# A change to a kernel

A Trainium2 kernel in raw Bass. Each change is traced through the code before it is run; then its result is given, and at the end why.

## The inputs

From the reference program:

~~~python
kernel_name = 'mk_dlrm_tower_d1_rec_r8_303dd6'
~~~

The reference program's inputs, by name, type and shape:

~~~text
dense_ctx: float32 [1024, 16]
ids: int32 [1024, 32]
tbl_0: float32 [12500, 64]
tbl_1: float32 [125000, 64]
tbl_2: float32 [1000, 64]
tbl_3: float32 [12500, 64]
tbl_4: float32 [12500, 64]
tbl_5: float32 [125000, 64]
tbl_6: float32 [12500, 64]
tbl_7: float32 [125000, 64]
tbl_8: float32 [1000, 64]
tbl_9: float32 [1000, 64]
tbl_10: float32 [1000, 64]
tbl_11: float32 [1000, 64]
tbl_12: float32 [1250, 64]
tbl_13: float32 [1000, 64]
tbl_14: float32 [1250, 64]
tbl_15: float32 [12500, 64]
tbl_16: float32 [1250, 64]
tbl_17: float32 [1000, 64]
tbl_18: float32 [12500, 64]
tbl_19: float32 [1250, 64]
tbl_20: float32 [12500, 64]
tbl_21: float32 [12500, 64]
tbl_22: float32 [1250, 64]
tbl_23: float32 [1000, 64]
tbl_24: float32 [1250, 64]
tbl_25: float32 [1250, 64]
tbl_26: float32 [1000, 64]
tbl_27: float32 [1000, 64]
tbl_28: float32 [1000, 64]
tbl_29: float32 [1000, 64]
tbl_30: float32 [1000, 64]
tbl_31: float32 [1000, 64]
W_top1: float32 [512, 512]
b_top1: float32 [512]
W_top2: float32 [512, 256]
b_top2: float32 [256]
W_top3: float32 [256, 1]
L0_rec_kernel: float32 [64, 496, 64]
~~~

## The kernel

This version passes the check below.

~~~python
from contextlib import ExitStack
import numpy as np
import concourse.bass as bass
from concourse import mybir
F32 = mybir.dt.float32
F32R = mybir.dt.float32r
I32 = mybir.dt.int32
ALU = mybir.AluOpType
ACT = mybir.ActivationFunctionType
AX_X = mybir.AxisListType.X
P = 128
FIELDS = 32
EMBED = 64
BATCH = 1024
DENSE = 16
HID1, HID2 = 512, 256
TILES = BATCH // P
PAIRS = FIELDS * (FIELDS - 1) // 2
BANK = 8
FULL = 2 * BANK
GROUP = 4
GROUPS = FIELDS // GROUP
AHEAD = 3
DSLOTS = AHEAD + 1
CHUNK = BANK
CHUNKS = PAIRS // CHUNK
KSLOTS = 4
USLOTS = 3
K_AHEAD = 3
def pair(j, i):
    return j * (j - 1) // 2 + i
def plan_blocks():
    groups = []
    for g in range(GROUPS):
        blocks = []
        for j in range(GROUP * g, GROUP * g + GROUP):
            if j == 0:
                continue
            if j > FULL:
                blocks += [[(j, 0, FULL)], [(j, FULL, j - FULL)]]
            elif blocks and sum(n for _, _, n in blocks[-1]) + j <= FULL:
                blocks[-1].append((j, 0, j))
            else:
                blocks.append([(j, 0, j)])
        groups.append(blocks)
    return groups
GROUP_BLOCKS = plan_blocks()
BLOCKS = [b for g in GROUP_BLOCKS for b in g]
NB = len(BLOCKS)
FIRST = [sum(len(b) for b in GROUP_BLOCKS[:g]) for g in range(GROUPS + 1)]
WIDTH = [sum(n for _, _, n in b) for b in BLOCKS]
START = [sum(WIDTH[:k]) for k in range(NB + 1)]
FULLS = [k for k in range(NB) if WIDTH[k] == FULL]
ON_ACT = set(FULLS[1:13])
NA = len(ON_ACT)
NV = NB - NA
A_INDEX = {k: n for n, k in enumerate(sorted(ON_ACT))}
V_INDEX = {k: n for n, k in enumerate(k for k in range(NB) if k not in ON_ACT)}
assert NB % USLOTS == 0 and NA % 2 == 0 and NV % 2 == 0
MLP_AT = {3: 0, 4: 1, 5: 2, 6: 3}
def chunks_for(k):
    return -(-START[min(k, NB - 1) + 1] // CHUNK)
def turn_block(g):
    return min(FIRST[g] + USLOTS, FIRST[g + 1]) - 1
def build(nc, ids, tables, k_pairs, dense, w1, b1, w2, b2, w3, ident, out):
    with ExitStack() as ctx:
        def sb(name, shape, dt=F32):
            return ctx.enter_context(nc.sbuf_tensor(name, shape, dt))
        def sem(name):
            return ctx.enter_context(nc.semaphore(name))
        k_split = sb("k_split", [P, PAIRS * EMBED], F32R)
        k_raw = sb("k_raw", [EMBED, KSLOTS, CHUNK * EMBED])
        emb = [sb(f"emb{u}", [P, FIELDS * EMBED]) for u in range(2)]
        split_t = sb("split_t", [P, 2, GROUP // 2, 2, P], F32R)
        twice_t = sb("twice_t", [P, DSLOTS, GROUP // 2, 2, 2, P], F32R)
        prod_v = sb("prod_v", [P, 2, FULL * EMBED])
        prod_a = sb("prod_a", [P, 2, FULL * EMBED])
        h0 = [sb(f"h0_{u}", [P, 512]) for u in range(2)]
        h0_t = sb("h0_t", [P, 4, P])
        h1_t = sb("h1_t", [P, 4, P])
        h2_t = sb("h2_t", [P, 2, P])
        y_row = sb("y_row", [1, P])
        w1_sb = sb("w1_sb", [P, 4, HID1])
        w2_sb = sb("w2_sb", [P, 4, HID2])
        w3_sb = sb("w3_sb", [P, 2])
        b1_sb = sb("b1_sb", [P, 4])
        b2_sb = sb("b2_sb", [P, 2])
        id_sb = sb("id_sb", [P, P])
        ids_all = sb("ids_all", [P, TILES, FIELDS], I32)
        ids_now = [sb(f"ids_now{u}", [P, FIELDS], I32) for u in range(2)]
        u_ps = [ctx.enter_context(nc.psum_tensor(f"u_ps{s}", [P, FULL * EMBED], F32)) for s in range(USLOTS)]
        t_ps = ctx.enter_context(nc.psum_tensor("t_ps", [P, 512], F32))[:, 0:GROUP // 2 * P].rearrange(
            "p (m b) -> p m b", b=P)
        mlp_ps = ctx.enter_context(nc.psum_tensor("mlp_ps", [P, 4, P], F32))
        ids_loaded = sem("ids_loaded")
        ids_copied = sem("ids_copied")
        id_loaded = sem("id_loaded")
        weights_loaded = sem("weights_loaded")
        dense_loaded = [sem(f"dense_loaded{u}") for u in range(2)]
        gathered = [[sem(f"gathered{u}_{g}") for g in range(GROUPS)] for u in range(2)]
        k_loaded = [sem(f"k_loaded{s}") for s in range(KSLOTS)]
        k_hi_done = sem("k_hi_done")
        k_lo_done = sem("k_lo_done")
        transposed = sem("transposed")
        hi_done = sem("hi_done")
        lo_done = sem("lo_done")
        doubled = [sem(f"doubled{s}") for s in range(DSLOTS)]
        u_ready = sem("u_ready")
        multiplied = sem("multiplied")
        summed_v = sem("summed_v")
        summed_a = sem("summed_a")
        mlp_mm = sem("mlp_mm")
        mlp_out = sem("mlp_out")
        stored = sem("stored")
        block = ctx.enter_context(nc.Block())
        @block.gpsimd
        def _(pool):
            pool.wait_ge(ids_loaded, 16)
            copies_register = pool.alloc_register("copies")
            def tile(t, u):
                copies = t + 1
                if not isinstance(t, int):
                    pool.reg_mov(copies_register, t + 1)
                    copies = pool.snap(copies_register)
                nc.gpsimd.tensor_copy(ids_now[u][:], ids_all[:, t, :]).then_inc(ids_copied, 1)
                pool.wait_ge(ids_loaded, 16)
                pool.wait_ge(ids_copied, copies)
                for f in range(FIELDS):
                    nc.gpsimd.indirect_dma_start(
                        emb[u][:, f * EMBED:(f + 1) * EMBED], None, tables[f],
                        bass.IndirectOffsetOnAxis(ap=ids_now[u][:, f:f + 1], axis=0),
                    ).then_inc(gathered[u][f // GROUP], 16)
            tile(0, 0)
            tile(1, 1)
            with pool.Fori(1, TILES // 2) as it:
                for u in range(2):
                    t = 2 * it + u
                    pool.wait_ge(multiplied, (t - 1) * NB)
                    tile(t, u)
        @block.sync
        def _(sp):
            sp.dma_start(ids_all[:], ids.rearrange("(t p) f -> p t f", p=P)).then_inc(ids_loaded, 16)
            sp.dma_start(id_sb[:], ident).then_inc(id_loaded, 16)
            def double(t, g):
                sp.wait_ge(lo_done, t * GROUPS + g + 1)
                for parity in range(2):
                    for half in range(2):
                        sp.dma_start(
                            twice_t[half * EMBED:(half + 1) * EMBED, g % DSLOTS, :, parity].bitcast(F32),
                            split_t[parity * EMBED:(parity + 1) * EMBED, g % 2].bitcast(F32),
                        ).then_inc(doubled[g % DSLOTS], 16)
            def load_dense(t, u):
                sp.dma_start(h0[u][:, PAIRS:], dense[bass.ts(t, P), :]).then_inc(dense_loaded[u], 16)
            def tile(t, u, last=False):
                for g in range(GROUPS):
                    if g + AHEAD < GROUPS:
                        double(t, g + AHEAD)
                    elif not last:
                        double(t + 1, g + AHEAD - GROUPS)
                    if g == 1:
                        load_dense(t, u)
            for g in range(AHEAD):
                double(0, g)
            sp.dma_start(w1_sb[:], w1.rearrange("(c p) n -> p c n", p=P)).then_inc(weights_loaded, 16)
            sp.dma_start(w2_sb[:], w2.rearrange("(c p) n -> p c n", p=P)).then_inc(weights_loaded, 16)
            sp.dma_start(w3_sb[:], w3).then_inc(weights_loaded, 16)
            sp.dma_start(b1_sb[:], b1).then_inc(weights_loaded, 16)
            sp.dma_start(b2_sb[:], b2).then_inc(weights_loaded, 16)
            tile(0, 0)
            with sp.Fori(1, TILES - 1, 2) as t1:
                for d in range(2):
                    tile(t1 + d, (1 + d) % 2)
            tile(TILES - 1, (TILES - 1) % 2, last=True)
            sp.wait_ge(stored, 16 * TILES)
        @block.scalar
        def _(act):
            act.sem_inc(mlp_out, 1)
            def load_k(c):
                act.dma_start(
                    k_raw[:, c % KSLOTS], k_pairs[:, c * CHUNK * EMBED:(c + 1) * CHUNK * EMBED],
                ).then_inc(k_loaded[c % KSLOTS], 16)
            k_next = [0]
            def round_k(upto):
                while k_next[0] < min(upto, CHUNKS):
                    c = k_next[0]
                    act.wait_ge(k_loaded[c % KSLOTS], 16 * (c // KSLOTS + 1))
                    nc.scalar.activation(
                        k_split[0:EMBED, c * CHUNK * EMBED:(c + 1) * CHUNK * EMBED], k_raw[:, c % KSLOTS], ACT.Copy,
                    ).then_inc(k_hi_done, 1)
                    if c >= 2 and c - 2 + KSLOTS < CHUNKS:
                        act.wait_ge(k_lo_done, c - 1)
                        load_k(c - 2 + KSLOTS)
                    k_next[0] += 1
            def round_group(t, g, reused=True):
                act.wait_ge(transposed, t * GROUPS + g + 1)
                if reused:
                    before = g - 2 if g >= 2 else g - 2 + GROUPS
                    turn = (t if g >= 2 else t - 1) * (GROUPS // DSLOTS) + before // DSLOTS
                    act.wait_ge(doubled[before % DSLOTS], 64 * (turn + 1))
                nc.scalar.activation(split_t[:, g % 2, :, 0], t_ps, ACT.Copy).then_inc(hi_done, 1)
            def sum_block(t, u, k):
                act.wait_ge(multiplied, t * NB + k + 1)
                s = A_INDEX[k] % 2
                for n in range(WIDTH[k]):
                    product = prod_a[:, s, n * EMBED:(n + 1) * EMBED]
                    last = nc.scalar.activation(product, product, ACT.Copy,
                                                accum_out=h0[u][:, START[k] + n:START[k] + n + 1])
                last.then_inc(summed_a, 1)
            def mlp_step(t, step):
                act.wait_ge(mlp_mm, 4 * t + step + 1)
                if step == 0:
                    last = nc.scalar.activation(h0_t[:], mlp_ps[:], ACT.Copy)
                elif step == 1:
                    for m in range(4):
                        last = nc.scalar.activation(h1_t[:, m], mlp_ps[:, m], ACT.Relu, bias=b1_sb[:, m:m + 1])
                elif step == 2:
                    for m in range(2):
                        last = nc.scalar.activation(h2_t[:, m], mlp_ps[:, m], ACT.Relu, bias=b2_sb[:, m:m + 1])
                else:
                    act.wait_ge(stored, 16 * t)
                    last = nc.scalar.activation(y_row[:], mlp_ps[0:1, 0], ACT.Copy)
                last.then_inc(mlp_out, 1)
                if step == 3:
                    act.wait_ge(mlp_out, 4 * t + 5)
                    act.dma_start(out[:, bass.ts(t, P)], y_row[:]).then_inc(stored, 16)
            def tile(t, u, first=False, last=False):
                for g in range(GROUPS):
                    if first:
                        round_k(chunks_for(FIRST[g] + K_AHEAD))
                    if not first and g in MLP_AT:
                        mlp_step(t - 1, MLP_AT[g])
                    for k in range(FIRST[g], FIRST[g + 1]):
                        if first:
                            round_k(chunks_for(k + K_AHEAD + 1))
                        if k in ON_ACT:
                            sum_block(t, u, k)
                        if k == turn_block(g):
                            if g + AHEAD < GROUPS:
                                round_group(t, g + AHEAD)
                            elif not last:
                                round_group(t + 1, g + AHEAD - GROUPS)
            for c in range(KSLOTS):
                load_k(c)
            round_k(chunks_for(0))
            for g in range(AHEAD):
                round_group(0, g, reused=g >= 2)
            act.wait_ge(weights_loaded, 80)
            tile(0, 0, first=True)
            with act.Fori(1, TILES - 1, 2) as t1:
                for d in range(2):
                    tile(t1 + d, (1 + d) % 2)
            tile(TILES - 1, (TILES - 1) % 2, last=True)
            for step in range(4):
                mlp_step(TILES - 1, step)
        @block.vector
        def _(dve):
            k_next = [0]
            def split_k(upto):
                while k_next[0] < min(upto, CHUNKS):
                    c = k_next[0]
                    cols = slice(c * CHUNK * EMBED, (c + 1) * CHUNK * EMBED)
                    dve.wait_ge(k_hi_done, c + 1)
                    nc.vector.tensor_tensor(k_split[EMBED:P, cols], k_raw[:, c % KSLOTS],
                                            k_split[0:EMBED, cols].bitcast(F32), ALU.subtract).then_inc(k_lo_done, 1)
                    k_next[0] += 1
            def split_group(t, g):
                dve.wait_ge(hi_done, t * GROUPS + g + 1)
                nc.vector.tensor_tensor(split_t[:, g % 2, :, 1], t_ps,
                                        split_t[:, g % 2, :, 0].bitcast(F32), ALU.subtract).then_inc(lo_done, 1)
            def multiply(t, u, k):
                dve.wait_ge(u_ready, t * NB + k + 1)
                if k in ON_ACT:
                    a = A_INDEX[k]
                    if a >= 2 or not isinstance(t, int) or t > 0:
                        dve.wait_ge(summed_a, t * NA + a - 1)
                    product = prod_a[:, a % 2]
                else:
                    v = V_INDEX[k]
                    if v >= 2 or not isinstance(t, int) or t > 0:
                        dve.wait_ge(summed_v, t * NV + v - 1)
                    product = prod_v[:, v % 2]
                at = 0
                for j, i, n in BLOCKS[k]:
                    cols = slice(at * EMBED, (at + n) * EMBED)
                    last = nc.vector.tensor_tensor(product[:, cols], u_ps[k % USLOTS][:, cols],
                                                   emb[u][:, i * EMBED:(i + n) * EMBED], ALU.mult)
                    at += n
                last.then_inc(multiplied, 1)
            def sum_block(t, u, k):
                dve.wait_ge(multiplied, t * NB + k + 1)
                product = prod_v[:, V_INDEX[k] % 2, 0:WIDTH[k] * EMBED]
                nc.vector.tensor_reduce(h0[u][:, START[k]:START[k] + WIDTH[k]],
                                        product.rearrange("p (n e) -> p n e", e=EMBED), AX_X, ALU.add,
                                        ).then_inc(summed_v, 1)
            def tile(t, u, first=False, last=False):
                pending = None
                for g in range(GROUPS):
                    for k in range(FIRST[g], FIRST[g + 1]):
                        if first:
                            split_k(chunks_for(k + K_AHEAD))
                        if k == FIRST[g + 1] - 1:
                            if g + AHEAD < GROUPS:
                                split_group(t, g + AHEAD)
                            elif not last:
                                split_group(t + 1, g + AHEAD - GROUPS)
                        multiply(t, u, k)
                        if pending is not None:
                            sum_block(t, u, pending)
                            pending = None
                        if k not in ON_ACT:
                            pending = k
                if pending is not None:
                    sum_block(t, u, pending)
            split_k(chunks_for(0))
            for g in range(AHEAD):
                split_group(0, g)
            tile(0, 0, first=True)
            with dve.Fori(1, TILES - 1, 2) as t1:
                for d in range(2):
                    tile(t1 + d, (1 + d) % 2)
            tile(TILES - 1, (TILES - 1) % 2, last=True)
        @block.tensor
        def _(pe):
            def transpose_group(t, g, u):
                turn = (t // 2 if isinstance(t, int) else (t - u) // 2) + 1
                pe.wait_ge(gathered[u][g], 16 * GROUP * turn)
                if g > 0 or not isinstance(t, int) or t > 0:
                    pe.wait_ge(lo_done, t * GROUPS + g)
                for m in range(GROUP // 2):
                    f = GROUP * g + 2 * m
                    last = nc.tensor.transpose(t_ps[:, m], emb[u][:, f * EMBED:(f + 2) * EMBED], id_sb[:])
                last.then_inc(transposed, 1)
            def block_u(t, k):
                if k >= USLOTS or not isinstance(t, int) or t > 0:
                    pe.wait_ge(multiplied, t * NB + k + 1 - USLOTS)
                at = 0
                for j, i, n in BLOCKS[k]:
                    slot = j // GROUP % DSLOTS
                    done = 0
                    while done < n:
                        m = min(n - done, BANK - (at + done) % BANK)
                        dst = u_ps[k % USLOTS][:, (at + done) * EMBED:(at + done + m) * EMBED]
                        src = k_split[:, (pair(j, i) + done) * EMBED:(pair(j, i) + done + m) * EMBED]
                        for part in range(2):
                            last = nc.tensor.matmul(dst, twice_t[:, slot, j % GROUP // 2, j % 2, part], src,
                                                    start=(part == 0), stop=(part == 1))
                        done += m
                    at += n
                last.then_inc(u_ready, 1)
            def mlp_step(t, u, step):
                pe.wait_ge(mlp_out, 4 * t + step + 1)
                if step == 0:
                    pe.wait_ge(summed_v, (t + 1) * NV)
                    pe.wait_ge(summed_a, (t + 1) * NA)
                    turn = (t // 2 if isinstance(t, int) else (t - u) // 2) + 1
                    pe.wait_ge(dense_loaded[u], 16 * turn)
                    for c in range(4):
                        last = nc.tensor.transpose(mlp_ps[:, c], h0[u][:, c * P:(c + 1) * P], id_sb[:])
                elif step == 1:
                    for m in range(4):
                        for c in range(4):
                            last = nc.tensor.matmul(mlp_ps[:, m], w1_sb[:, c, m * P:(m + 1) * P], h0_t[:, c],
                                                    start=(c == 0), stop=(c == 3))
                elif step == 2:
                    for m in range(2):
                        for c in range(4):
                            last = nc.tensor.matmul(mlp_ps[:, m], w2_sb[:, c, m * P:(m + 1) * P], h1_t[:, c],
                                                    start=(c == 0), stop=(c == 3))
                else:
                    for c in range(2):
                        last = nc.tensor.matmul(mlp_ps[0:1, 0], w3_sb[:, c:c + 1], h2_t[:, c],
                                                start=(c == 0), stop=(c == 1))
                last.then_inc(mlp_mm, 1)
            def tile(t, u, first=False, last=False):
                for g in range(GROUPS):
                    if not first and g in MLP_AT:
                        mlp_step(t - 1, 1 - u, MLP_AT[g])
                    pe.wait_ge(doubled[g % DSLOTS], 64 * (t * (GROUPS // DSLOTS) + g // DSLOTS + 1))
                    for k in range(FIRST[g], FIRST[g + 1]):
                        if first:
                            pe.wait_ge(k_lo_done, chunks_for(k))
                        block_u(t, k)
                        if k == turn_block(g):
                            if g + AHEAD < GROUPS:
                                transpose_group(t, g + AHEAD, u)
                            elif not last:
                                transpose_group(t + 1, g + AHEAD - GROUPS, 1 - u)
            pe.wait_ge(id_loaded, 16)
            for g in range(AHEAD):
                transpose_group(0, g, 0)
            pe.wait_ge(weights_loaded, 80)
            tile(0, 0, first=True)
            with pe.Fori(1, TILES - 1, 2) as t1:
                for d in range(2):
                    tile(t1 + d, (1 + d) % 2)
            tile(TILES - 1, (TILES - 1) % 2, last=True)
            for step in range(4):
                mlp_step(TILES - 1, (TILES - 1) % 2, step)
def by_partition(v):
    return np.ascontiguousarray(np.asarray(v).reshape(-1, P).T)
def kernel(**inputs):
    import concourse.bacc as bacc
    from concourse.bass_utils import run_bass_kernel_spmd
    order = [i * (2 * FIELDS - i - 1) // 2 + j - i - 1 for j in range(FIELDS) for i in range(j)]
    w1 = np.asarray(inputs["W_top1"])
    k = np.asarray(inputs["L0_rec_kernel"])
    arrays = {
        "ids": np.asarray(inputs["ids"]),
        "k_pairs": np.ascontiguousarray(k[:, order, :]).reshape(EMBED, PAIRS * EMBED),
        "dense": np.asarray(inputs["dense_ctx"]),
        "w1": np.concatenate([w1[:PAIRS][order], w1[PAIRS:]], axis=0),
        "b1": by_partition(inputs["b_top1"]),
        "w2": np.asarray(inputs["W_top2"]),
        "b2": by_partition(inputs["b_top2"]),
        "w3": by_partition(inputs["W_top3"]),
        "ident": np.eye(P, dtype=np.float32),
    }
    for f in range(FIELDS):
        arrays[f"tbl_{f}"] = np.asarray(inputs[f"tbl_{f}"])
    nc = bacc.Bacc("TRN2", target_bir_lowering=False, num_devices=1)
    ap = {n: nc.dram_tensor(n, a.shape, mybir.dt.from_np(a.dtype), kind="ExternalInput").ap()
          for n, a in arrays.items()}
    out = nc.dram_tensor("out", (1, BATCH), F32, kind="ExternalOutput").ap()
    build(nc, ap["ids"], [ap[f"tbl_{f}"] for f in range(FIELDS)], ap["k_pairs"], ap["dense"],
          ap["w1"], ap["b1"], ap["w2"], ap["b2"], ap["w3"], ap["ident"], out)
    r = run_bass_kernel_spmd(nc, [arrays], core_ids=[0])
    return r.results[0]["out"].reshape(BATCH, 1)
~~~

## The check

Each version is built for the chip and then run in the instruction-level simulator with its race detector on. The run must end, and the outputs must be finite and agree with the reference within bounds. A version can fail by a data race, a semaphore race, a deadlock, NaN or inf, wrong values, a read of memory that it has not written, or a refusal by the build. The simulator fills memory that was never written with NaN and refuses most reads of bytes that still belong to an earlier tile.

## Change 1, to the kernel above

~~~diff
--- before.py
+++ after.py
@@ -37,7 +37,8 @@
             if j == 0:
                 continue
             if j > FULL:
-                blocks += [[(j, 0, FULL)], [(j, FULL, j - FULL)]]
+                n = BANK if j - BANK <= FULL else FULL
+                blocks += [[(j, 0, n)], [(j, n, j - n)]]
             elif blocks and sum(n for _, _, n in blocks[-1]) + j <= FULL:
                 blocks[-1].append((j, 0, j))
             else:
@@ -50,13 +51,12 @@
 FIRST = [sum(len(b) for b in GROUP_BLOCKS[:g]) for g in range(GROUPS + 1)]
 WIDTH = [sum(n for _, _, n in b) for b in BLOCKS]
 START = [sum(WIDTH[:k]) for k in range(NB + 1)]
-FULLS = [k for k in range(NB) if WIDTH[k] == FULL]
-ON_ACT = set(FULLS[1:13])
-NA = len(ON_ACT)
-NV = NB - NA
-A_INDEX = {k: n for n, k in enumerate(sorted(ON_ACT))}
-V_INDEX = {k: n for n, k in enumerate(k for k in range(NB) if k not in ON_ACT)}
-assert NB % USLOTS == 0 and NA % 2 == 0 and NV % 2 == 0
+PSLOTS = 4
+ACT_SHARE = 0.40
+ON_ACT = [round(w * ACT_SHARE) for w in WIDTH]
+assert NB % USLOTS == 0 and 2 * NB % PSLOTS == 0
+def product_slot(u, k):
+    return (u * NB + k) % PSLOTS
 MLP_AT = {3: 0, 4: 1, 5: 2, 6: 3}
 def chunks_for(k):
     return -(-START[min(k, NB - 1) + 1] // CHUNK)
@@ -73,8 +73,7 @@
         emb = [sb(f"emb{u}", [P, FIELDS * EMBED]) for u in range(2)]
         split_t = sb("split_t", [P, 2, GROUP // 2, 2, P], F32R)
         twice_t = sb("twice_t", [P, DSLOTS, GROUP // 2, 2, 2, P], F32R)
-        prod_v = sb("prod_v", [P, 2, FULL * EMBED])
-        prod_a = sb("prod_a", [P, 2, FULL * EMBED])
+        prod = sb("prod", [P, PSLOTS, FULL * EMBED])
         h0 = [sb(f"h0_{u}", [P, 512]) for u in range(2)]
         h0_t = sb("h0_t", [P, 4, P])
         h1_t = sb("h1_t", [P, 4, P])
@@ -200,9 +199,8 @@
                 nc.scalar.activation(split_t[:, g % 2, :, 0], t_ps, ACT.Copy).then_inc(hi_done, 1)
             def sum_block(t, u, k):
                 act.wait_ge(multiplied, t * NB + k + 1)
-                s = A_INDEX[k] % 2
-                for n in range(WIDTH[k]):
-                    product = prod_a[:, s, n * EMBED:(n + 1) * EMBED]
+                for n in range(ON_ACT[k]):
+                    product = prod[:, product_slot(u, k), n * EMBED:(n + 1) * EMBED]
                     last = nc.scalar.activation(product, product, ACT.Copy,
                                                 accum_out=h0[u][:, START[k] + n:START[k] + n + 1])
                 last.then_inc(summed_a, 1)
@@ -232,8 +230,7 @@
                     for k in range(FIRST[g], FIRST[g + 1]):
                         if first:
                             round_k(chunks_for(k + K_AHEAD + 1))
-                        if k in ON_ACT:
-                            sum_block(t, u, k)
+                        sum_block(t, u, k)
                         if k == turn_block(g):
                             if g + AHEAD < GROUPS:
                                 round_group(t, g + AHEAD)
@@ -269,16 +266,10 @@
                                         split_t[:, g % 2, :, 0].bitcast(F32), ALU.subtract).then_inc(lo_done, 1)
             def multiply(t, u, k):
                 dve.wait_ge(u_ready, t * NB + k + 1)
-                if k in ON_ACT:
-                    a = A_INDEX[k]
-                    if a >= 2 or not isinstance(t, int) or t > 0:
-                        dve.wait_ge(summed_a, t * NA + a - 1)
-                    product = prod_a[:, a % 2]
-                else:
-                    v = V_INDEX[k]
-                    if v >= 2 or not isinstance(t, int) or t > 0:
-                        dve.wait_ge(summed_v, t * NV + v - 1)
-                    product = prod_v[:, v % 2]
+                if k >= PSLOTS or not isinstance(t, int) or t > 0:
+                    dve.wait_ge(summed_a, t * NB + k + 1 - PSLOTS)
+                    dve.wait_ge(summed_v, t * NB + k + 1 - PSLOTS)
+                product = prod[:, product_slot(u, k)]
                 at = 0
                 for j, i, n in BLOCKS[k]:
                     cols = slice(at * EMBED, (at + n) * EMBED)
@@ -288,12 +279,11 @@
                 last.then_inc(multiplied, 1)
             def sum_block(t, u, k):
                 dve.wait_ge(multiplied, t * NB + k + 1)
-                product = prod_v[:, V_INDEX[k] % 2, 0:WIDTH[k] * EMBED]
-                nc.vector.tensor_reduce(h0[u][:, START[k]:START[k] + WIDTH[k]],
+                product = prod[:, product_slot(u, k), ON_ACT[k] * EMBED:WIDTH[k] * EMBED]
+                nc.vector.tensor_reduce(h0[u][:, START[k] + ON_ACT[k]:START[k + 1]],
                                         product.rearrange("p (n e) -> p n e", e=EMBED), AX_X, ALU.add,
                                         ).then_inc(summed_v, 1)
             def tile(t, u, first=False, last=False):
-                pending = None
                 for g in range(GROUPS):
                     for k in range(FIRST[g], FIRST[g + 1]):
                         if first:
@@ -304,13 +294,9 @@
                             elif not last:
                                 split_group(t + 1, g + AHEAD - GROUPS)
                         multiply(t, u, k)
-                        if pending is not None:
-                            sum_block(t, u, pending)
-                            pending = None
-                        if k not in ON_ACT:
-                            pending = k
-                if pending is not None:
-                    sum_block(t, u, pending)
+                        if k > 0:
+                            sum_block(t, u, k - 1)
+                sum_block(t, u, NB - 1)
             split_k(chunks_for(0))
             for g in range(AHEAD):
                 split_group(0, g)
@@ -350,8 +336,8 @@
             def mlp_step(t, u, step):
                 pe.wait_ge(mlp_out, 4 * t + step + 1)
                 if step == 0:
-                    pe.wait_ge(summed_v, (t + 1) * NV)
-                    pe.wait_ge(summed_a, (t + 1) * NA)
+                    pe.wait_ge(summed_v, (t + 1) * NB)
+                    pe.wait_ge(summed_a, (t + 1) * NB)
                     turn = (t // 2 if isinstance(t, int) else (t - u) // 2) + 1
                     pe.wait_ge(dense_loaded[u], 16 * turn)
                     for c in range(4):
~~~

### Trace

**Step 1. The diff, hunk by hunk.**
- `plan_blocks`: for `j > FULL` the split point becomes `n = BANK if j - BANK <= FULL else FULL`. It alters WIDTH, START and the `u_ps` shapes used.
- Constants: `FULLS`, `NA`, `NV`, `A_INDEX` and `V_INDEX` go. `PSLOTS = 4`, `ON_ACT` (now a list of counts) and `product_slot` arrive.
- SBUF: `prod_v` and `prod_a` (2 slots each) become `prod` (4 slots).
- ACT `sum_block`: sums the first `ON_ACT[k]` columns of every block and increments `summed_a`.
- ACT `tile`: `sum_block` is called for every k.
- DVE `multiply`: waits on `summed_a` and `summed_v` at `t * NB + k + 1 - PSLOTS`.
- DVE `sum_block`: reduces columns from `ON_ACT[k]` to `WIDTH[k]`.
- DVE `tile`: `pending` goes. Block k-1 is summed after multiply k, and NB-1 at the end.
- PE `mlp_step`: step 0 waits for `(t + 1) * NB` on both sums.

**Step 2. Block plan by hand.** Widths per group are:
- g0: 6.
- g1: 15, 7.
- g2: 8, 9, 10, 11.
- g3: 12, 13, 14, 15.
- g4: 16, 8, 9, 8, 10, 8, 11.
- g5: 8, 12, 8, 13, 8, 14, 8, 15.
- g6: 8, 16, 16, 9, 16, 10, 16, 11.
- g7: 16, 12, 16, 13, 16, 14, 16, 15.

The block counts are 1, 2, 4, 4, 7, 8, 8, 8, so NB = 42 and FIRST = 0, 1, 3, 7, 11, 18, 26, 34, 42. The largest width is 16. For j = 24, `j - BANK` is 16, which still fits. For j = 25 it is 17, so n = 16 and the rest is 9. The assert holds: 42 % 3 = 0 and 84 % 4 = 0. Pairs stay contiguous because `(j, n, j - n)` follows `(j, 0, n)`.

**Step 3. PSUM.** Does any matmul cross a bank? `m = min(n - done, BANK - (at + done) % BANK)` caps each piece at 8 * 64 = 512 fp32, cut at bank boundaries. The three `u_ps` slots take 2 banks each, and `t_ps` and `mlp_ps` take one each, giving 8 banks. Nothing grows.

**Step 4. Space and operands.** `prod` is 4 * 1024 * 4 = 16384 bytes per partition, equal to the two old buffers together. `ON_ACT` by width: 6→2, 7→3, 8→3, 9→4, 10→4, 11→4, 12→5, 13→5, 14→6, 15→6, 16→6. It is never 0, so `last` is always bound in ACT's `sum_block`. It is never the whole width, so the reduce is never empty. ACT reads and writes SBUF, and the DVE reduce works along the free axis, so both operands are legal.

**Step 5. Slot reuse.** Let G = t * 42 + k. Is `product_slot(u, k)` equal to G % 4? For even t, 42 * t is a multiple of 84, so it is k % 4 with u = 0. For odd t it is (42 + k) % 4 with u = 1. They agree. Multiply G overwrites the slot of G-4 and waits for both sums to reach G-3, meaning blocks 0 to G-4 are finished. At t = 0, k = 4 the value is 1. At t = 1, k = 0 it is 39, covering block 38, whose slot 2 equals 42 % 4. The two waits order the reuse.

**Step 6. Overlap within a block.** ACT rewrites columns 0 to `ON_ACT[k]` in place while DVE reads `ON_ACT[k]` to `WIDTH[k]`. The products are disjoint, and so are the `h0` columns `START[k] + n` and `START[k] + ON_ACT[k]:START[k + 1]`. Both readers wait `multiplied >= t * NB + k + 1`, so this is ordered.

**Step 7. DVE's own sums.** Does `multiply` wait on a sum that DVE issues later? Before multiply G, the sums up to G-2 have been issued, and G-4 is the one needed. There is no self-block.

**Step 8. Is there a circular wait between ACT and DVE now that ACT sums every block?** ACT's `tile` runs `sum_block(t, u, k)` and only afterwards `if k == turn_block(g): round_group(...)`. DVE's `tile` runs `split_group` at `k == FIRST[g + 1] - 1`, before `multiply(t, u, k)`. Therefore `turn_block(g)` matters wherever it equals the last block of g.
- g0: min(0 + 3, 1) - 1 = 0, and the last block is 0. Equal.
- g1: min(1 + 3, 3) - 1 = 2, and the last block is 2. Equal.
- g2: min(6, 7) - 1 = 5, and the last block is 6.
- g3: turn 9, last 10. g4: 13 and 17. g5: 20 and 25. g6: 28 and 33. g7: 36 and 41.

**Step 9. Tile 0, g0, with numbers.** ACT's preamble issues `round_group(0, 0)` to `round_group(0, 2)`, so `hi_done` reaches 3. DVE's preamble splits groups 0 to 2, so `lo_done` reaches 3.

DVE then enters `tile(0, 0, first=True)` with k = 0. After `split_k`, the test `k == FIRST[1] - 1` is true and `g + AHEAD` is 3, so `split_group(0, 3)` runs `dve.wait_ge(hi_done, 4)`. `multiply(0, 0, 0)` stands behind it on DVE's queue, so `multiplied` is 0.

ACT enters `tile` with g = 0, k = 0. It rounds K chunks and calls `sum_block(0, 0, 0)`, whose first line is `act.wait_ge(multiplied, 1)`. The fourth increment of `hi_done` comes from `round_group(0, 3)`, which stands behind that wait on ACT's queue.

**Step 10. Can anything else release it?** `multiplied` is incremented only by DVE's `last.then_inc(multiplied, 1)`. `hi_done` is incremented only by ACT's `round_group`. PE finishes block 0, and `transpose_group(0, 3, 0)` needs only `lo_done >= 3`, so `transposed` reaches 4, but that feeds neither of the two waits. SP and Pool touch neither semaphore. ACT's `round_k` at k = 0 might be suspected of blocking earlier. Its chunks need `k_lo_done`, and DVE's `split_k(chunks_for(3))` covers START[4] = 36 pairs, 5 chunks. ACT's `round_k(chunks_for(4))` covers START[5] = 45, 6 chunks. For c = 5 it waits for `k_lo_done >= 4`, which DVE supplies. ACT thus arrives at the `multiplied` wait, and the cycle closes.

**Step 11. Why the earlier order had no cycle.** Formerly ACT summed only blocks in `ON_ACT`, drawn from the width-16 blocks starting at k = 11. At k = 0 and k = 2 ACT went straight to `round_group`. The removed `if k in ON_ACT` carried that condition.

**Step 12. Remaining places.** PE step 0 waits for `(t + 1) * 42` on both sums, matching one increment per block on each engine. Pool's `(t - 1) * NB` keeps its meaning. Neither is reached.

**Step 13. Weighing.** No data fault turned up in slots, widths or banks. The ACT–DVE cycle at block 0 of tile 0 depends on no timing: DVE waits for `hi_done` 4, and ACT waits for `multiplied` 1. The same pattern would recur at block 2. The forecast is a hang before the first product is formed.

Verdict before the run: it deadlocks (chance of passing: 2 in 100).

### Result

The version deadlocked.

~~~text
DeadlockException: Deadlock detected!
simulate(): machine quiescent with 25 timeline(s) still parked — deadlock:
  core 0 I-2373: parked on SemWait { wait: SyncWait { sync_type: semaphore, id: 129, ant_name: Some("hi_done"), wait_mode: sem_ge_imm, wait_value: Some(4), wait_reg: None }, receive_overhead_ns: 7 }
  core 0 I-3835: parked on SemWait { wait: SyncWait { sync_type: semaphore, id: 130, ant_name: Some("lo_done"), wait_mode: sem_ge_imm, wait_value: Some(4), wait_reg: None }, receive_overhead_ns: 29 }
[cut]
~~~

## Trying a fix

Step 9 found this cycle. I-2373 is DVE in `split_group(0, 3)`, waiting for `hi_done` 4 ahead of its first product. `lo_done` 4 in I-3835 is downstream: both SP's `double(0, 3)` and PE's `transpose_group(0, 4)` ask for it. The repair must put `multiply` ahead of `split_group`.

~~~diff
--- before.py
+++ after.py
@@ -289,4 +289,5 @@
                         if first:
                             split_k(chunks_for(k + K_AHEAD))
+                        multiply(t, u, k)
                         if k == FIRST[g + 1] - 1:
                             if g + AHEAD < GROUPS:
@@ -294,5 +295,4 @@
                             elif not last:
                                 split_group(t + 1, g + AHEAD - GROUPS)
-                        multiply(t, u, k)
                         if k > 0:
                             sum_block(t, u, k - 1)
~~~

Multiply 0 needs only `u_ready` 1, so ACT can sum block 0 and raise `hi_done` to 4. Block 2 follows the same order, and elsewhere `turn_block(g)` is below the last block. PE needs group g + 3 only three groups later, so the later split closes no new cycle. Space and counts stay. The risk is a second fault among the K chunks, the MLP steps or the loop, hidden until now; none was found. Chance of passing: 90 in 100.

The patched version passed the check.

The pass confirms that the new order ends this deadlock and that the simulator finds no race or wrong value; the patched version was not run on a chip. The patch cures the fault. It gives up the split ahead of a group's last product, also in groups 2 to 7, where nothing demanded it. "The repair must put `multiply` ahead of `split_group`" is too strong: by the code, ACT's `round_group` ahead of its `sum_block` would also break the cycle. "PE needs group g + 3 only three groups later" is false: `transpose_group(0, 4, 0)` asks for `lo_done` 4 in group 1. The later split still closes no cycle there, because PE has issued block 0, which `multiply(0, 0, 0)` needs, before it reaches that wait.

## Why change 1 failed

The rule comes from the code: an engine's stream blocks at an unmet wait, so a wait must not stand ahead of an increment that the awaited engine needs first. Before the change the first block ACT summed was k = 12, past groups 0 and 1. The Trainium skill's page on debugging hangs lists an unsatisfiable set of semaphore waits as a cause of hangs, so a chip would hang too (not run).

The trace in hindsight. The forecast was right. Steps 8 to 10 decided it: the turn block equals the last block in groups 0 and 1, and the two facing waits close the cycle. The message confirms the one on `hi_done`; its printed part does not show ACT's.

Step 10 is false in "SP and Pool touch neither semaphore": Pool waits on `multiplied` through `pool.wait_ge(multiplied, (t - 1) * NB)`. It increments neither, so the conclusion stands. The same step's "needs only `lo_done >= 3`" leaves out the wait on `gathered[0][3]`, which Pool's gathers for tile 0 satisfy.

Step 12's "Neither is reached" is false for Pool: after the gathers of tiles 0 and 1 nothing holds it back from its loop's wait for `multiplied` 42, where it stays. Only PE's MLP step is not reached.

Step 13's recurrence at block 2 follows from the code, but the failing run stopped earlier. The patched version's pass supports the slot, width and bank checks of steps 2 to 7 in the simulator only.

To carry over. When an engine gains a wait, check each signal it issues after that wait: if the engine that must satisfy the wait needs that signal first, directly or through another engine, they lock. In this kernel the places to test are the shortest groups, where the turn block and the last block coincide.
